# A change to a kernel

A Trainium2 kernel in Tile for eight cores. Each change is traced through the code before it is run; then its result is given, and at the end why.

## The inputs

From the reference program:

~~~python
kernel_name = 'mk_sandwich_d1_jaxref_r8_70da3d'
~~~

The reference program's inputs, by name, type and shape, before any split over the cores:

~~~text
L0_attn_x: bfloat16 [4, 512, 256]
L0_attn_Wqkv: bfloat16 [256, 768]
L0_attn_Wlr: bfloat16 [256, 12]
L0_attn_Wm: bfloat16 [256, 4]
L0_attn_bm: bfloat16 [4]
L0_attn_Ws: bfloat16 [256, 4]
L0_attn_bs: bfloat16 [4]
L0_attn_Wo: bfloat16 [256, 256]
L0_attn_w0: bfloat16 [4, 64, 64]
L0_attn_w1: bfloat16 [4, 64, 64]
L0_attn_w2: bfloat16 [4, 64, 64]
L0_attn_o_norm_g: bfloat16 [64]
L0_attn_qk_scale: bfloat16 [256, 2]
L0_attn_qk_offset: bfloat16 [256, 2]
L0_ffn_proj1: bfloat16 [1024, 256]
L0_ffn_proj1_bias: bfloat16 [1024]
L0_ffn_proj2: bfloat16 [256, 1024]
L0_ffn_proj2_bias: bfloat16 [256]
L0_ffn_gate_w: bfloat16 [256, 8]
~~~

## The kernel

This version passes the check below. Lines that stand in the diff are not repeated here, as marked.

~~~python
import math
import ml_dtypes
import numpy as np
import concourse.bass as bass
from concourse import mybir
F32, F16, BF16 = mybir.dt.float32, mybir.dt.float16, mybir.dt.bfloat16
ALU = mybir.AluOpType
ACT = mybir.ActivationFunctionType
AX = mybir.AxisListType
NS = [
    (4.0848, -6.8946, 2.927),
    (3.9505, -6.3029, 2.6377),
    (3.7418, -5.5913, 2.3037),
    (2.8769, -3.1427, 1.2046),
    (2.8366, -3.0525, 1.2012),
# ... lines 16 to 21 stand in the diff
        "L0_attn_x": (("core_a", "core_b"), None, None),
        "L0_attn_Wlr": (None, h),
        "L0_attn_Wm": (None, h),
        "L0_attn_bm": (h,),
        "L0_attn_Ws": (None, h),
        "L0_attn_bs": (h,),
        "L0_attn_w0": (h, None, None),
        "L0_attn_w1": (h, None, None),
        "L0_attn_w2": (h, None, None),
        "L0_attn_qk_scale": (h, None),
        "L0_attn_qk_offset": (h, None),
    }
def kernel(tc, ins, outs):
    nc = tc.nc
    pe, dve, act, pool, sp = nc.tensor, nc.vector, nc.scalar, nc.gpsimd, nc.sync
# ... lines 37 to 43 stand in the diff
    sel = np.zeros((128, 64))
# ... lines 45 to 140 stand in the diff
            dve.bn_stats(st[0:p], src)
            mv = WK.tile([128, 2], F32, name="ln_mv")
# ... lines 143 to 426 stand in the diff
                    mm(pa[:], wq[:, kb, k * 128 : (k + 1) * 128], xnT[:, kb, :], start=(kb == 0), stop=(kb == 1))
                act.activation(aqT[:, k, :], pa[:], ACT.Identity, scale=qsc[:, k : k + 1], bias=qsc[:, 2 + k : 3 + k])
            for c in range(4):
                w0 = 128 if c == 0 else 0
                pS = PS.tile([128, 256], F32, name="pS", tag="m")
                mm(pS[:, w0:256], aqT[:, 0, c * 128 : (c + 1) * 128],
                   aqT[:, 1, c * 128 - 128 + w0 : (c + 1) * 128], start=True, stop=False)
                mm(pS[:, w0:256], ident_b, amask[:, w0:256], start=False, stop=True)
                mx = WK.tile([128, 1], F32, name="amx")
                dve.tensor_reduce(mx[:], pS[:, w0:256], AX.X, ALU.max, negate=True)
                pr = WK.tile([128, 256], F16, name="apr")
                rsum = WK.tile([128, 1], F32, name="ars")
                act.activation(pr[:, w0:256], pS[:, w0:256], ACT.Exp, bias=mx[:], accum_out=rsum[:])
                ri = WK.tile([128, 1], F32, name="ari")
                dve.reciprocal(ri[:], rsum[:])
                tp = PS.tile([128, 2, 128], F16, name="atp", tag="m")
                ks = [1] if c == 0 else [0, 1]
                for k in ks:
                    pe.transpose(tp[:, k, :], pr[:, k * 128 : (k + 1) * 128], ident_h)
                prT = WK.tile([128, 2, 128], F16, name="aprT")
                act.activation(prT[:, ks[0] : 2, :], tp[:, ks[0] : 2, :], ACT.Copy)
                pv = PS.tile([128, 128], F32, name="apv", tag="m")
                for k in ks:
                    mm(pv[:], prT[:, k, :], vraw[:, c - 1 + k, :], start=(k == ks[0]), stop=(k == 1))
                at = P1.tile([128, 128], F32, name=f"att{c}")
                act.activation(at[:], pv[:], ACT.Copy, scale=ri[:])
                att.append(at)
        p1T = P1.tile([128, 2, 1024], BF16, name="p1T")
        p2T = P1.tile([128, 8, 256], BF16, name="p2T")
        def ffn_weights():
            for b in range(8):
                tp = PS.tile([128, 2, 128], BF16, name="f1tp", tag="m")
                for k in range(2):
                    pe.transpose(tp[:, k, :], p1n[:, b, k * 128 : (k + 1) * 128], ident_b)
                nc.any.tensor_copy(p1T[:, :, b * 128 : (b + 1) * 128], tp[:])
            for b in range(8):
                tp = PS.tile([128, 2, 128], BF16, name="f2tp", tag="m")
                for k in range(2):
# ... lines 465 to 471 stand in the diff
                nc.any.tensor_copy(xres[:, 2 * k : 2 * k + 2, :].rearrange("p a b -> p (a b)"), px[:])
        fin = P1.tile([64, 4, 256], BF16, name="fin")
        alls = [P1.tile([64, 8, 256], BF16, name=f"all{c}") for c in range(4)]
        def ffn(c):
            o = WK.tile([128, 128], BF16, name="o")
            dve.tensor_tensor(o[:], ttt[c][:], att[c][:], ALU.add)
            rv = P1.tile([128, 128], BF16, name=f"rv{c}")
            with tc.collective(replica_groups=GROUPS, shared_outs=[rv[:]], sems=1) as cc:
                inc = cc.remote_dma_broadcast_einops(
                    rv[:], o[:], remote_sem=cc.sems[0], rearrange="R (S i) d -> S (R i) d"
                )
                cc.wait_inc(cc.sems[0], inc, acquire=[rv[:]])
            tp = PS.tile([128, 128], BF16, name="rtp", tag="m")
            pe.transpose(tp[:], rv[:], ident_b)
            oT = WK.tile([128, 2, 4, 16], BF16, name="oT")
            dve.tensor_copy(oT[:], tp[:].rearrange("p (b h i) -> p h b i", b=4, h=2))
            py = PS.tile([64, 256], F32, name="py", tag="m")
            for k in range(2):
                mm(py[:], oT[:, k, :, :].rearrange("p b i -> p (b i)"), wo[:, k, :], start=(k == 0), stop=(k == 1))
            y = WK.tile([64, 256], F32, name="y")
            ln(py[:], y[:], 64)
            x1 = WK.tile([64, 256], F32, name="x1")
            dve.tensor_tensor(x1[:], y[:], xres[:, c, :], ALU.add)
            x2 = WK.tile([64, 256], BF16, name="x2")
            ln(x1[:], x2[:], 64)
            tp = PS.tile([128, 2, 64], BF16, name="x2tp", tag="m")
            for k in range(2):
                pe.transpose(tp[:, k, :], x2[:, k * 128 : (k + 1) * 128], ident_b[0:64, 0:64])
            x2T = WK.tile([128, 2, 64], BF16, name="x2T")
            dve.tensor_copy(x2T[:], tp[:])
            phh = PS.tile([128, 8, 64], F32, name="phh", tag="m")
            for b in range(8):
                mm(phh[:, b, :], b1r[:, b * 128 : (b + 1) * 128], e0[:, 0:64], start=True, stop=False)
                for k in range(2):
                    mm(phh[:, b, :], p1T[:, k, b * 128 : (b + 1) * 128], x2T[:, k, :], start=False, stop=(k == 1))
# ... lines 507 to 513 stand in the diff
            ln(pf[:], y2[:], 64)
            dve.tensor_tensor(fin[:, c, :], y2[:], x1[:], ALU.add)
            with tc.collective(replica_groups=GROUPS, shared_outs=[alls[c][:]], sems=1) as cc:
                inc = cc.remote_dma_broadcast_einops(
                    alls[c][:], fin[:, c, :], remote_sem=cc.sems[0], repeat="R p f -> S p R f"
                )
                cc.wait_inc(cc.sems[0], inc, acquire=[alls[c][:]])
            dst = out.rearrange("b (c s i) e -> c b i s e", c=4, s=8)
            for b_ in range(4):
# ... lines 523 to 539 stand in the diff
~~~

## The check

Each version is built for the chip and then run in the instruction-level simulator with its race detector on. The run must end, and the outputs must be finite and agree with the reference within bounds. A version can fail by a data race, a semaphore race, a deadlock, NaN or inf, wrong values, a read of memory that it has not written, or a refusal by the build. The simulator fills memory that was never written with NaN and refuses most reads of bytes that still belong to an earlier tile. Tile gives a tile its slot at its first write; tiles of one tag take their slots in the order in which the code first writes them, while other ready work may be reordered; a deadlock over slots is found when the kernel is built. The race detector takes semaphore waits and drains, with what follows from them, as order. Queue order serves between TensorE's matmuls and transposes, except in the row-tile case below; on another engine it does not order a compute instruction's write after an earlier compute instruction's read, whatever the distance. It also counts as data races, when nothing orders them, two engines on one PSUM bank and 32-partition quadrant, reads included; two matmuls from different row tiles of one tiling mode into one bank and quadrant; and two Pool instructions in which different Q7 cores both read or both write the same 16 partitions, the cores being counted from each operand's start partition. A wait on an engine's compute instruction covers its earlier compute instructions. Most reads of SBUF or PSUM bytes last written under another tensor's name are refused, padding included.

## Change 1, to the kernel above

~~~diff
--- before.py
+++ after.py
@@ -16,6 +16,9 @@
 ]
 LR_INV = float(0.01 + np.log(-np.expm1(-0.01)))
 GROUPS = [list(range(8))]
+ORDER = (1, 2, 0)
+SLOT = {1: 0, 2: 1, 0: 2}
+US = (slice(0, 64), slice(64, 128))
 def input_shard_spec():
     h = "hbm"
     return {
@@ -37,7 +40,7 @@
     I = {k[3:]: v[tuple(slice(None) for _ in v.shape)] for k, v in ins.items()}
     out = outs[0]
     eye = np.eye(128)
-    bd = np.kron(np.eye(2), np.ones((64, 64)))
+    est = np.concatenate([np.eye(64), np.eye(64)], 0)
     qi = np.arange(128)[:, None]
     kj = np.arange(128)[None, :]
     am = np.concatenate([np.where(kj >= qi, 0, -1e30), np.where(kj <= qi, 0, -1e30)], 1)
@@ -45,96 +48,93 @@
     for b_ in range(4):
         for i in range(16):
             sel[b_ * 32 + i, b_ * 16 + i] = 1
-    cb_np = np.concatenate([eye, am, sel], 1).astype(ml_dtypes.bfloat16)
-    ch_np = np.concatenate(
-        [eye] + [(a / c) * eye for a, b, c in NS[1:]] + [(b / c) * eye for a, b, c in NS[1:]], 1
-    ).astype(np.float16)
-    cf_np = np.concatenate([bd, NS[0][0] * eye], 1).astype(np.float32)
+    e0_np = np.zeros((128, 128))
+    e0_np[0] = 1
+    br_np = np.zeros((128, 6))
+    br_np[0] = LR_INV
+    cb_np = np.concatenate([eye, est, e0_np, br_np, np.zeros((128, 4)), am, sel], 1).astype(ml_dtypes.bfloat16)
+    ch_np = np.concatenate([eye] + [(b / c) * est for a, b, c in NS[1:]], 1).astype(np.float16)
+    cf_np = np.concatenate([a * est for a, b, c in NS] + [np.ones((128, 64))], 1).astype(np.float32)
     cb_d = nc.inline_tensor(cb_np, name="const_b")
     ch_d = nc.inline_tensor(ch_np, name="const_h")
     cf_d = nc.inline_tensor(cf_np, name="const_f")
     def mm(o, l, r, start=True, stop=True):
         return pe.matmul(o, l, r, start=start, stop=stop)
+    def mm2(o, l, r, start=True, stop=True):
+        for s in US:
+            mm(o[s, :], l[s, :], r[s, :], start=start, stop=stop)
     with (
         tc.sbuf_pool(name="pers", bufs=1) as P1,
         tc.sbuf_pool(name="work", bufs=3) as WK,
-        tc.psum_pool(name="ps", bufs=2) as PS,
+        tc.psum_pool(name="ps", bufs=4) as PS,
     ):
         h = sp.partition_id() % 2
         xb = P1.tile([128, 4, 256], BF16, name="xb")
         wq = P1.tile([128, 2, 394], BF16, name="wq")
+        ch = P1.tile([128, 384], F16, name="ch")
+        cb = P1.tile([128, 650], BF16, name="cb")
+        cf = P1.tile([128, 384], F32, name="cf")
+        wst = P1.tile([128, 3, 64], BF16, name="wst")
+        wo = P1.tile([128, 2, 256], BF16, name="wo")
+        qks = P1.tile([128, 4], BF16, name="qks")
+        gbc = P1.tile([128, 64], BF16, name="gbc")
+        p1n = P1.tile([128, 8, 256], BF16, name="p1n")
+        p2n = P1.tile([128, 2, 1024], BF16, name="p2n")
+        bias = P1.tile([128, 1280], BF16, name="bias")
+        halfs = P1.tile([128, 8], F32, name="halfs")
+        onesc = P1.tile([128, 1], F16, name="onesc")
         xsrc = I["attn_x"][0].rearrange("(c p) e -> p c e", p=128)
+        wsrc = I["attn_Wqkv"].rearrange("(k p) (t f) -> p k t f", p=128, t=3)
         sp.dma_start(out=xb[:, 0, :], in_=xsrc[:, 0, :])
         act.dma_start(out=xb[:, 1:4, :], in_=xsrc[:, 1:4, :])
-        wsrc = I["attn_Wqkv"].rearrange("(k p) (t f) -> p k t f", p=128, t=3)
         for k in range(2):
             sp.dma_start(
                 out=wq[:, k, 0:384].rearrange("p (t f) -> p t f", t=3),
                 in_=wsrc[:, k, :, bass.ds(h * 128, 128)],
             )
-        ch = P1.tile([128, 9 * 128], F16, name="ch")
         pool.dma_start(out=ch[:], in_=ch_d[:])
+        pool.dma_start(out=cb[:], in_=cb_d[:])
         for nm, lo, n in (("attn_Wlr", 384, 6), ("attn_Wm", 390, 2), ("attn_Ws", 392, 2)):
-            pool.dma_start(
-                out=wq[:, :, lo : lo + n],
-                in_=I[nm].rearrange("(k p) f -> p k f", p=128),
-            )
-        cb = P1.tile([128, 448], BF16, name="cb")
-        pool.dma_start(out=cb[:], in_=cb_d[:])
-        cf = P1.tile([128, 256], F32, name="cf")
+            pool.dma_start(out=wq[:, :, lo : lo + n], in_=I[nm].rearrange("(k p) f -> p k f", p=128))
+        for j, nm in ((0, "attn_w0"), (2, "attn_w2"), (1, "attn_w1")):
+            sp.dma_start(out=wst[:, j, :], in_=I[nm].rearrange("u r c -> (u r) c"))
+        ident_h, ident_b, est_b, e0 = ch[:, 0:128], cb[:, 0:128], cb[:, 128:192], cb[:, 192:320]
+        brow = cb[:, 320:330]
+        amask = cb[:, 330:586]
+        selb = cb[:, 586:650]
+        aI = lambda i: cf[:, i * 64 : (i + 1) * 64]
+        ones_f = cf[:, 320:384]
+        bI = lambda i: ch[:, 128 + (i - 1) * 64 : 128 + i * 64]
+        b1r, b2r = bias[:, 0:1024], bias[:, 1024:1280]
+        pool.memset(halfs[:, 0:4], 0.5)
+        pool.memset(halfs[:, 4:8], -0.5)
+        sp.dma_start(out=brow[0:1, 6:8], in_=I["attn_bm"].unsqueeze(0))
+        sp.dma_start(out=brow[0:1, 8:10], in_=I["attn_bs"].unsqueeze(0))
         sp.dma_start(out=cf[:], in_=cf_d[:])
-        ident_h, ident_b = ch[:, 0:128], cb[:, 0:128]
-        amask = cb[:, 128:384]
-        selb = cb[:, 384:448]
-        maskf, aI0 = cf[:, 0:128], cf[:, 128:256]
-        aI = lambda i: ch[:, i * 128 : (i + 1) * 128]
-        bI = lambda i: ch[:, (4 + i) * 128 : (5 + i) * 128]
-        brow = P1.tile([128, 394], BF16, name="brow")
-        pool.memset(brow[:], 0.0)
-        pool.memset(brow[0:1, 384:390], LR_INV)
-        e0 = P1.tile([128, 128], BF16, name="e0")
-        pool.memset(e0[:], 0.0)
-        pool.memset(e0[0:1, :], 1.0)
-        pool.dma_start(out=brow[0:1, 390:392], in_=I["attn_bm"].unsqueeze(0))
-        pool.dma_start(out=brow[0:1, 392:394], in_=I["attn_bs"].unsqueeze(0))
-        wst = P1.tile([128, 3, 64], BF16, name="wst")
-        for j, nm in enumerate(("attn_w0", "attn_w1", "attn_w2")):
-            sp.dma_start(out=wst[:, j, :], in_=I[nm].rearrange("u r c -> (u r) c"))
-        wo = P1.tile([128, 2, 256], BF16, name="wo")
-        sp.dma_start(out=wo[:], in_=I["attn_Wo"].rearrange("(k p) f -> p k f", p=128))
-        qks = P1.tile([128, 4], BF16, name="qks")
         sp.dma_start(out=qks[:, 0:2], in_=I["attn_qk_scale"])
         sp.dma_start(out=qks[:, 2:4], in_=I["attn_qk_offset"])
-        gbc = P1.tile([128, 64], BF16, name="gbc")
         sp.dma_start(out=gbc[:], in_=I["attn_o_norm_g"].partition_broadcast(128))
-        p1n = P1.tile([128, 8, 256], BF16, name="p1n")
-        act.dma_start(out=p1n[:], in_=I["ffn_proj1"].rearrange("(b p) e -> p b e", p=128))
-        p2n = P1.tile([128, 2, 1024], BF16, name="p2n")
-        act.dma_start(out=p2n[:], in_=I["ffn_proj2"].rearrange("(b p) e -> p b e", p=128))
-        b1r = P1.tile([128, 1024], BF16, name="b1r")
-        pool.memset(b1r[:], 0.0)
+        sp.dma_start(out=wo[:], in_=I["attn_Wo"].rearrange("(k p) f -> p k f", p=128))
+        sp.dma_start(out=p1n[:], in_=I["ffn_proj1"].rearrange("(b p) e -> p b e", p=128))
+        sp.dma_start(out=p2n[:], in_=I["ffn_proj2"].rearrange("(b p) e -> p b e", p=128))
+        WTs, W1bs = [], []
+        for v in range(2):
+            t0 = P1.tile([128, 128], BF16, name=f"wT0_{v}")
+            t2 = P1.tile([128, 128], BF16, name=f"wT2_{v}")
+            t1 = P1.tile([128, 128], BF16, name=f"w1b_{v}")
+            for t in (t0, t2, t1):
+                dve.memset(t[:], 0.0)
+            WTs.append({0: t0, 2: t2})
+            W1bs.append(t1)
+        dve.memset(onesc[:], 1.0 / 128)
+        dve.memset(bias[:], 0.0)
         sp.dma_start(out=b1r[0:1, :], in_=I["ffn_proj1_bias"].unsqueeze(0))
-        b2r = P1.tile([128, 256], BF16, name="b2r")
-        pool.memset(b2r[:], 0.0)
         sp.dma_start(out=b2r[0:1, :], in_=I["ffn_proj2_bias"].unsqueeze(0))
-        halfs = P1.tile([128, 8], F32, name="halfs")
-        pool.memset(halfs[:, 0:4], 0.5)
-        pool.memset(halfs[:, 4:8], -0.5)
-        onesc = P1.tile([128, 1], F16, name="onesc")
-        pool.memset(onesc[:], 1.0 / 128)
         def rstd(var_ap, eps, n=1, p=128):
             v = WK.tile([128, n], F32, name="rs_v")
             dve.tensor_scalar(v[0:p], var_ap, eps, None, ALU.add)
             r = WK.tile([128, n], F32, name="rs_r")
             pool.tensor_tensor(r[0:p], v[0:p], halfs[0:p, 4 : 4 + n], ALU.pow)
-            return r
-        def inv_norm(ss_ap, eps, n=1):
-            t = WK.tile([128, n], F32, name="in_t")
-            pool.tensor_tensor(t[:], ss_ap, halfs[:, 0:n], ALU.pow)
-            u = WK.tile([128, n], F32, name="in_u")
-            dve.tensor_scalar(u[:], t[:], eps, None, ALU.add)
-            r = WK.tile([128, n], F32, name="in_r")
-            dve.reciprocal(r[:], u[:])
             return r
         def ln(src, dst, p):
             st = WK.tile([128, 6], F32, name="ln_st")
@@ -143,284 +143,318 @@
             dve.bn_aggr(mv[0:p], st[0:p])
             r = rstd(mv[0:p, 1:2], 1e-5, 1, p)
             dve.tensor_scalar(dst, src, mv[0:p, 0:1], r[0:p, 0:1], ALU.subtract, ALU.mult)
-        xr = P1.tile([128, 1024], BF16, name="xr")
-        with tc.collective(replica_groups=GROUPS, shared_outs=[xr[:]], sems=1) as cc:
-            inc = cc.remote_dma_broadcast_einops(
-                xr[:], xb[:].rearrange("p c e -> p (c e)"), remote_sem=cc.sems[0], rearrange="R (S i) f -> S (R i) f"
-            )
-            cc.wait_inc(cc.sems[0], inc, acquire=[xr[:]])
-        Wm, Wn, WT, nrm = [], [], [], []
-        for j in range(3):
-            wn = P1.tile([128, 128], BF16, name=f"wn{j}")
-            pool.memset(wn[:], 0.0)
-            pool.tensor_copy(wn[0:64, 0:64], wst[0:64, j, :])
-            pool.tensor_copy(wn[64:128, 64:128], wst[64:128, j, :])
-            wmj = P1.tile([128, 128], F32, name=f"wm{j}")
-            pool.tensor_copy(wmj[:], wn[:])
-            Wn.append(wn)
-            Wm.append(wmj)
-            nrm.append(P1.tile([128, 1], F32, name=f"nrm{j}"))
-        WT = [P1.tile([128, 128], BF16, name=f"wT{j}") for j in range(3)]
-        W1g = P1.tile([128, 2, 128], BF16, name="w1g")
-        def w_transposes():
-            for j in range(3):
-                tp = PS.tile([128, 128], BF16, name="wtp", tag=f"c{j}")
-                pe.transpose(tp[:], Wn[j][:], ident_b)
-                if j == 1:
-                    act.activation(W1g[:, 0, :], tp[:], ACT.Copy)
-                    dve.tensor_tensor(
-                        W1g[:, 1, :].rearrange("p (u o) -> p u o", u=2),
-                        tp[:].rearrange("p (u o) -> p u o", u=2),
-                        gbc[:].unsqueeze(1).to_broadcast([128, 2, 64]),
-                        ALU.mult,
-                    )
-                elif j == 0:
-                    act.activation(WT[j][:], tp[:], ACT.Copy)
-                else:
-                    dve.tensor_copy(WT[j][:], tp[:])
-        w_transposes()
-        sqs = WK.tile([128, 3], F32, name="sqs")
-        for j in range(3):
-            junk = WK.tile([128, 64], F32, name="junk64")
-            act.activation(junk[:], wst[:, j, :], ACT.Square, accum_out=sqs[:, j : j + 1])
-        for j in range(3):
-            pool.tensor_tensor(nrm[j][:], sqs[:, j : j + 1], halfs[:, 0:1], ALU.pow)
+        cbank = [PS.tile([128, 8, 64], F32, name=f"cb{j}", tag=f"c{j}", bufs=1) for j in range(3)]
+        kbank = PS.tile([128, 4, 128], F32, name="kbank", tag="k", bufs=1)
+        turn = [0, 0, 0]
+        def chain_ps(j):
+            turn[j] = (turn[j] + 1) % 8
+            return cbank[j][:, turn[j], :]
+        def bc2(ap):
+            return ap.rearrange("p (u d) -> p u d", u=2)
         xnT = P1.tile([128, 2, 512], F16, name="xnT")
-        qkvT, kq, sm = [], [], []
         vraw = P1.tile([128, 4, 128], F16, name="vraw")
         smt = P1.tile([128, 4, 10], F32, name="smt")
-        for c in range(4):
+        qkvT = [P1.tile([128, 3, 128], F16, name=f"qT{c}") for c in range(4)]
+        kv = [P1.tile([128, 256], F16, name=f"kv{c}") for c in range(4)]
+        def l2(z, fac_t, n, dst, tag):
+            sq = WK.tile([128, 64 * n], F32, name=f"sq{tag}")
+            act.activation(sq[:], z, ACT.Square)
+            ss = WK.tile([128, n], F32, name=f"ss{tag}")
+            dve.tensor_reduce(ss[:], sq[:].rearrange("p (g d) -> p g d", g=n), AX.X, ALU.add)
+            t = WK.tile([128, n], F32, name=f"l2t{tag}")
+            pool.tensor_tensor(t[:], ss[:], halfs[:, 0:n], ALU.pow)
+            dve.tensor_scalar(t[:], t[:], 2e-5, None, ALU.add)
+            dve.reciprocal(fac_t[:, 0:n], t[:])
+        def project(c):
             xn = WK.tile([128, 256], F16, name="xn")
             ln(xb[:, c, :], xn[:], 128)
             tp = PS.tile([128, 2, 128], F16, name="xtp", tag="m")
             for k in range(2):
                 pe.transpose(tp[:, k, :], xn[:, k * 128 : (k + 1) * 128], ident_h)
             act.activation(xnT[:, :, c * 128 : (c + 1) * 128], tp[:], ACT.Copy)
+            xc = lambda k: xnT[:, k, c * 128 : (c + 1) * 128]
             pq = PS.tile([128, 394], F32, name="pq", tag="m")
             for k in range(2):
-                mm(pq[:], xnT[:, k, c * 128 : (c + 1) * 128], wq[:, k, :], start=(k == 0), stop=False)
-            mm(pq[:], e0[:], brow[:], start=False, stop=True)
-            th = WK.tile([128, 384], F32, name="th")
-            act.activation(th[:], pq[:, 0:384], ACT.Tanh, scale=0.5)
-            z = WK.tile([128, 384], F32, name="z")
-            dve.scalar_tensor_tensor(z[:], th[:], 1.0, pq[:, 0:384], ALU.add, ALU.mult)
-            act.activation(vraw[:, c, :], pq[:, 256:384], ACT.Copy)
-            dve.tensor_copy(smt[:, c, :], pq[:, 384:394])
-            sq = WK.tile([128, 256], F32, name="sq")
-            act.activation(sq[:], z[:, 0:256], ACT.Square)
-            ss = WK.tile([128, 4], F32, name="ss")
-            dve.tensor_reduce(ss[:], sq[:].rearrange("p (g d) -> p g d", g=4), AX.X, ALU.add)
-            fac = WK.tile([128, 6], F32, name="fac")
-            t = WK.tile([128, 4], F32, name="l2t")
-            pool.tensor_tensor(t[:], ss[:], halfs[:, 0:4], ALU.pow)
-            dve.tensor_scalar(t[:], t[:], 2e-5, None, ALU.add)
-            dve.reciprocal(fac[:, 0:4], t[:])
-            dve.memset(fac[:, 4:6], 0.5)
-            qk = P1.tile([128, 384], F16, name=f"qk{c}")
+                mm(pq[:, 0:256], xc(k), wq[:, k, 128:384], start=(k == 0), stop=(k == 1))
+            th = WK.tile([128, 256], F32, name="th")
+            act.activation(th[:], pq[:, 0:256], ACT.Tanh, scale=0.5)
+            z = WK.tile([128, 256], F32, name="z")
+            dve.scalar_tensor_tensor(z[:], th[:], 1.0, pq[:, 0:256], ALU.add, ALU.mult)
+            fac = WK.tile([128, 4], F32, name="fac")
+            dve.memset(fac[:, 2:4], 0.5)
+            l2(z[:, 0:128], fac, 2, None, "k")
             dve.tensor_tensor(
-                qk[:].rearrange("p (g d) -> p g d", g=6),
-                z[:].rearrange("p (g d) -> p g d", g=6),
-                fac[:].unsqueeze(2).to_broadcast([128, 6, 64]),
+                kv[c][:].rearrange("p (g d) -> p g d", g=4),
+                z[:].rearrange("p (g d) -> p g d", g=4),
+                fac[:].unsqueeze(2).to_broadcast([128, 4, 64]),
                 ALU.mult,
             )
-            kq.append(qk)
-            tp = PS.tile([128, 3, 128], F16, name="qtp", tag="m")
-            for k in range(3):
-                pe.transpose(tp[:, k, :], qk[:, k * 128 : (k + 1) * 128], ident_h)
-            qT = P1.tile([128, 3, 128], F16, name=f"qT{c}")
-            act.activation(qT[:], tp[:], ACT.Copy)
-            qkvT.append(qT)
-        zl = smt[:, :, 0:6]
-        az = WK.tile([128, 4, 6], F32, name="az")
-        act.activation(az[:], zl, ACT.Abs)
-        ex = WK.tile([128, 4, 6], F32, name="ex")
-        act.activation(ex[:], az[:], ACT.Exp, scale=-1.0)
-        lx = WK.tile([128, 4, 6], F32, name="lx")
-        act.activation(lx[:], ex[:], ACT.Ln, bias=1.0)
+            tp = PS.tile([128, 2, 128], F16, name="qtp", tag="m")
+            for k in range(2):
+                pe.transpose(tp[:, k, :], kv[c][:, k * 128 : (k + 1) * 128], ident_h)
+            act.activation(qkvT[c][:, 1:3, :], tp[:], ACT.Copy)
+            ps = PS.tile([128, 10], F32, name="psm", tag="m")
+            for k in range(2):
+                mm(ps[:], xc(k), wq[:, k, 384:394], start=(k == 0), stop=False)
+            mm(ps[:], e0, brow, start=False, stop=True)
+            dve.tensor_copy(smt[:, c, :], ps[:])
+            act.activation(vraw[:, c, :], pq[:, 128:256], ACT.Copy)
+        def project_q(c):
+            pq = PS.tile([128, 128], F32, name="pqq", tag="m")
+            for k in range(2):
+                mm(pq[:], xnT[:, k, c * 128 : (c + 1) * 128], wq[:, k, 0:128], start=(k == 0), stop=(k == 1))
+            th = WK.tile([128, 128], F32, name="thq")
+            act.activation(th[:], pq[:], ACT.Tanh, scale=0.5)
+            z = WK.tile([128, 128], F32, name="zq")
+            dve.scalar_tensor_tensor(z[:], th[:], 1.0, pq[:], ALU.add, ALU.mult)
+            fac = WK.tile([128, 2], F32, name="facq")
+            l2(z[:], fac, 2, None, "q")
+            qn = WK.tile([128, 128], F16, name="qn")
+            dve.tensor_tensor(bc2(qn[:]), bc2(z[:]), fac[:].unsqueeze(2).to_broadcast([128, 2, 64]), ALU.mult)
+            tp = PS.tile([128, 128], F16, name="qqtp", tag="m")
+            pe.transpose(tp[:], qn[:], ident_h)
+            dve.tensor_copy(qkvT[c][:, 0, :], tp[:])
         lr = P1.tile([128, 4, 6], F32, name="lr")
-        dve.scalar_tensor_tensor(lr[:], zl, 0.0, lx[:], ALU.max, ALU.add)
-        tms = WK.tile([128, 4, 4], F32, name="tms")
-        act.activation(tms[:], smt[:, :, 6:10], ACT.Tanh, scale=0.5)
-        mom = P1.tile([128, 4, 2], F16, name="mom")
-        dve.tensor_scalar(mom[:], tms[:, :, 0:2], 0.5, 0.5, ALU.mult, ALU.add)
+        mmb = P1.tile([128, 4], F32, name="mmb")
         scl = P1.tile([128, 4, 2], F32, name="scl")
-        scl2 = WK.tile([128, 4, 2], F32, name="scl2")
-        dve.tensor_scalar(scl2[:], tms[:, :, 2:4], 0.5, 0.5, ALU.mult, ALU.add)
-        dve.tensor_tensor(scl[:], scl2[:], smt[:, :, 8:10], ALU.mult)
-        mmb = P1.tile([128, 4], F32, name="mmb")
-        pmm = PS.tile([128, 4], F32, name="pmm", tag="m")
-        momx = P1.tile([128, 4, 2, 64], F16, name="momx")
-        pool.tensor_copy(momx[:], mom[:].unsqueeze(3).to_broadcast([128, 4, 2, 64]))
-        for c in range(4):
-            mm(pmm[:, c : c + 1], momx[:, c, :, :].rearrange("p u o -> p (u o)"), onesc[:])
-        dve.tensor_copy(mmb[:], pmm[:])
-        rs_o = [None] * 4
+        kls = [[P1.tile([128, 128], F16, name=f"kl{c}_{j}") for j in range(3)] for c in range(3)]
+        def rates(c0, c1):
+            n = c1 - c0
+            zl = smt[:, c0:c1, 0:6]
+            az = WK.tile([128, n, 6], F32, name=f"az{n}")
+            act.activation(az[:], zl, ACT.Abs)
+            ex = WK.tile([128, n, 6], F32, name=f"ex{n}")
+            act.activation(ex[:], az[:], ACT.Exp, scale=-1.0)
+            lx = WK.tile([128, n, 6], F32, name=f"lx{n}")
+            act.activation(lx[:], ex[:], ACT.Ln, bias=1.0)
+            dve.scalar_tensor_tensor(lr[:, c0:c1, :], zl, 0.0, lx[:], ALU.max, ALU.add)
+        def gates(c0, c1):
+            n = c1 - c0
+            tms = WK.tile([128, n, 4], F32, name=f"tms{n}")
+            act.activation(tms[:], smt[:, c0:c1, 6:10], ACT.Tanh, scale=0.5)
+            scl2 = WK.tile([128, n, 2], F32, name=f"scl2{n}")
+            dve.tensor_scalar(scl2[:], tms[:, :, 2:4], 0.5, 0.5, ALU.mult, ALU.add)
+            dve.tensor_tensor(scl[:, c0:c1, :], scl2[:], smt[:, c0:c1, 8:10], ALU.mult)
+            if c0 == 0:
+                return
+            mom = WK.tile([128, n, 2], F32, name=f"mom{n}")
+            dve.tensor_scalar(mom[:], tms[:, :, 0:2], 0.5, 0.5, ALU.mult, ALU.add)
+            momx = WK.tile([128, n, 2, 64], F16, name=f"momx{n}")
+            dve.tensor_copy(momx[:], mom[:].unsqueeze(3).to_broadcast([128, n, 2, 64]))
+            pmm = PS.tile([128, 4], F32, name="pmm", tag="m")
+            for c in range(c0, c1):
+                mm(pmm[:, c : c + 1], momx[:, c - c0, :, :].rearrange("p u o -> p (u o)"), onesc[:])
+            dve.tensor_copy(mmb[:, c0:c1], pmm[:, c0:c1])
+        def weighted(c):
+            for j, (src, f) in ((1, (128, 0.5)), (2, (0, 0.5)), (0, (0, 0.25))):
+                l = WK.tile([128, 2], F32, name=f"lrw{j}")
+                pool.tensor_scalar(l[:], lr[:, c, j::3], f, 0.0, ALU.mult, ALU.add)
+                pool.tensor_tensor(
+                    bc2(kls[c][j][:]),
+                    bc2(kv[c][:, src : src + 128]),
+                    l[:].unsqueeze(2).to_broadcast([128, 2, 64]),
+                    ALU.mult,
+                )
+        nrm = P1.tile([128, 3], F32, name="nrm")
+        Wm = {j: wst[:, j, :] for j in range(3)}
+        W1g = [P1.tile([128, 2, 128], BF16, name=f"w1g{v}") for v in range(2)]
+        def place_T(v, j, wn):
+            tp = chain_ps(j)
+            mm2(tp, wn, est_b)
+            dve.tensor_copy(WTs[v % 2][j][0:64, 0:64], tp[0:64, :])
+            act.activation(WTs[v % 2][j][64:128, 64:128], tp[64:128, :], ACT.Copy)
+        def out_weights(v):
+            tp = PS.tile([128, 128], BF16, name="w1tp", tag="m")
+            pe.transpose(tp[:], W1bs[v % 2][:], ident_b)
+            act.activation(W1g[v % 2][:, 0, :], tp[:], ACT.Copy)
+            dve.tensor_tensor(
+                bc2(W1g[v % 2][:, 1, :]), bc2(tp[:]), gbc[:].unsqueeze(1).to_broadcast([128, 2, 64]), ALU.mult
+            )
+        def init_weights():
+            for j in (0, 2):
+                place_T(0, j, wst[:, j, :])
+            for s in US:
+                pool.tensor_copy(W1bs[0][s, s], wst[s, 1, :])
+        def init_norms():
+            sqs = WK.tile([128, 3], F32, name="sqs")
+            for j in range(3):
+                junk = WK.tile([128, 64], F32, name="junk64")
+                act.activation(junk[:], wst[:, j, :], ACT.Square, accum_out=sqs[:, SLOT[j] : SLOT[j] + 1])
+            pool.tensor_tensor(nrm[:], sqs[:], halfs[:, 0:3], ALU.pow)
+        Gp, GTp = {}, {}
+        def update(c):
+            v = c % 2
+            qT = qkvT[c]
+            pk = kbank
+            mm(pk[:, 0, :], qT[:, 1, :], WTs[v][0][:])
+            mm(pk[:, 1, :], qT[:, 1, :], WTs[v][2][:])
+            mm(pk[:, 2, :], qT[:, 2, :], W1bs[v][:])
+            th = WK.tile([128, 128], F16, name="gth")
+            act.activation(th[:], pk[:, 0, :], ACT.Tanh, scale=0.5)
+            hd = WK.tile([128, 2, 128], F16, name="ghb")
+            act.activation(hd[:], pk[:, 1:3, :], ACT.Copy)
+            hb, dh = hd[:, 0, :], hd[:, 1, :]
+            sg2 = WK.tile([128, 128], F16, name="gsg")
+            dve.scalar_tensor_tensor(sg2[:], th[:], 1.0, pk[:, 0, :], ALU.add, ALU.mult)
+            omt = WK.tile([128, 128], F16, name="gomt")
+            pool.tensor_scalar(omt[:], th[:], -1.0, 1.0, ALU.mult, ALU.add)
+            hid2 = WK.tile([128, 128], F16, name="ghid")
+            dve.tensor_tensor(hid2[:], sg2[:], hb, ALU.mult)
+            t = WK.tile([128, 128], F16, name="gt")
+            pool.tensor_tensor(t[:], hb, dh, ALU.mult)
+            dhb2 = WK.tile([128, 128], F16, name="gdhb")
+            dve.tensor_tensor(dhb2[:], sg2[:], dh, ALU.mult)
+            q1 = WK.tile([128, 128], F16, name="gq1")
+            dve.scalar_tensor_tensor(q1[:], sg2[:], -2.0, omt[:], ALU.add, ALU.mult)
+            dg4 = WK.tile([128, 128], F16, name="gdg")
+            dve.scalar_tensor_tensor(dg4[:], q1[:], 4.0, t[:], ALU.add, ALU.mult)
+            left = [dg4, kls[c][1], dhb2]
+            right = [kls[c][0], hid2, kls[c][2]]
+            ssp = WK.tile([128, 3], F32, name="ssp")
+            S = {}
+            for j in ORDER:
+                gT = chain_ps(j)
+                g = chain_ps(j)
+                for s in US:
+                    mm(gT[s, :], right[j][:, s], left[j][:, s])
+                for s in US:
+                    mm(g[s, :], left[j][:, s], right[j][:, s])
+                zb = P1.tile([128, 64], BF16, name=f"zb{j}_{v}")
+                G = P1.tile([128, 64], F32, name=f"G{j}_{v}")
+                if c == 0:
+                    dve.tensor_copy(zb[:], gT[:])
+                    act.activation(G[:], g[:], ACT.Copy)
+                else:
+                    m = mmb[:, c : c + 1]
+                    dve.scalar_tensor_tensor(zb[:], GTp[j][:], m, gT[:], ALU.mult, ALU.add)
+                    dve.scalar_tensor_tensor(G[:], Gp[j][:], m, g[:], ALU.mult, ALU.add)
+                GTp[j], Gp[j] = zb, G
+                junk = WK.tile([128, 64], F32, name="gjunk")
+                act.activation(junk[:], zb[:], ACT.Square, accum_out=ssp[:, SLOT[j] : SLOT[j] + 1])
+                S[j] = dict(Z=zb)
+            for lo, hi in ((0, 2), (2, 3)):
+                n = hi - lo
+                pn = kbank[:, 3, 0:2] if lo == 0 else kbank[:, 3, 64:66]
+                mm2(pn[:, 0:n], ones_f, ssp[:, lo:hi])
+                ss = WK.tile([128, n], F32, name=f"ssg{n}")
+                dve.tensor_copy(ss[:], pn[:, 0:n])
+                t1 = WK.tile([128, n], F32, name=f"nt{n}")
+                pool.tensor_tensor(t1[:], ss[:], halfs[:, 0:n], ALU.pow)
+                u = WK.tile([128, n], F32, name=f"nu{n}")
+                dve.tensor_scalar(u[:], t1[:], 1e-7, None, ALU.add)
+                s_ = WK.tile([128, n], F32, name=f"s{n}")
+                dve.reciprocal(s_[:], u[:])
+                a, b, cc_ = NS[0]
+                bs2 = WK.tile([128, n], F32, name=f"bs2{n}")
+                dve.scalar_tensor_tensor(bs2[:], s_[:], b, s_[:], ALU.mult, ALU.mult)
+                cs4 = WK.tile([128, n], F32, name=f"cs4{n}")
+                dve.scalar_tensor_tensor(cs4[:], bs2[:], cc_ / (b * b), bs2[:], ALU.mult, ALU.mult)
+                for j in ORDER:
+                    if lo <= SLOT[j] < hi:
+                        k = slice(SLOT[j] - lo, SLOT[j] - lo + 1)
+                        S[j].update(s=s_[:, k], bs2=bs2[:, k], cs4=cs4[:, k])
+            ssw = WK.tile([128, 3], F32, name="ssw")
+            wu = {}
+            for i in range(5):
+                a, b, cc_ = NS[i]
+                for j in ORDER:
+                    Z = S[j]["Z"]
+                    pA = chain_ps(j)
+                    mm2(pA, Z, Z)
+                    A = WK.tile([128, 64], F16 if i else BF16, name=f"A{j}{min(i, 1)}")
+                    act.activation(A[:], pA[:], ACT.Copy)
+                    S[j]["A"] = A
+                for j in ORDER:
+                    A = S[j]["A"]
+                    pB = chain_ps(j)
+                    Pm = WK.tile([128, 64], F16, name=f"P{j}")
+                    if i == 0:
+                        mm2(pB, A, A)
+                        tmp = WK.tile([128, 64], F32, name=f"tm{j}")
+                        dve.scalar_tensor_tensor(tmp[:], A[:], S[j]["bs2"], aI(0), ALU.mult, ALU.add)
+                        dve.scalar_tensor_tensor(Pm[:], pB[:], S[j]["cs4"], tmp[:], ALU.mult, ALU.add)
+                        X = WK.tile([128, 64], F16, name=f"X{j}")
+                        act.activation(X[:], Gp[j][:], ACT.Copy, scale=S[j]["s"])
+                        S[j]["X"] = X
+                    else:
+                        mm2(pB, A, A, stop=False)
+                        mm2(pB, A, bI(i), start=False)
+                        dve.scalar_tensor_tensor(Pm[:], pB[:], cc_, aI(i), ALU.mult, ALU.add)
+                    S[j]["P"] = Pm
+                for j in ORDER:
+                    Pm, X = S[j]["P"], S[j]["X"]
+                    if i < 4:
+                        pZ = chain_ps(j)
+                        mm2(pZ, X, Pm)
+                        Z2 = WK.tile([128, 64], F16, name=f"Z{j}")
+                        act.activation(Z2[:], pZ[:], ACT.Copy)
+                        pX = chain_ps(j)
+                        mm2(pX, Pm, X)
+                        X2 = WK.tile([128, 64], F16, name=f"X{j}")
+                        dve.tensor_copy(X2[:], pX[:])
+                        S[j]["Z"], S[j]["X"] = Z2, X2
+                    else:
+                        pX = chain_ps(j)
+                        mm2(pX, Pm, X)
+                        wu[j] = WK.tile([128, 64], F32, name=f"wu{j}")
+                        dve.tensor_tensor(wu[j][:], pX[:], Wm[j], ALU.add)
+                        junk = WK.tile([128, 64], F32, name="wjunk")
+                        act.activation(junk[:], wu[j][:], ACT.Square, accum_out=ssw[:, SLOT[j] : SLOT[j] + 1])
+            t3 = WK.tile([128, 3], F32, name="wt3")
+            pool.tensor_tensor(t3[:], ssw[:], halfs[:, 0:3], ALU.pow)
+            u3 = WK.tile([128, 3], F32, name="wu3")
+            dve.tensor_scalar(u3[:], t3[:], 1e-5, None, ALU.add)
+            r3 = WK.tile([128, 3], F32, name="wr3")
+            dve.reciprocal(r3[:], u3[:])
+            sl = lambda j: slice(SLOT[j], SLOT[j] + 1)
+            v1 = (c + 1) % 2
+            for j in (0, 2):
+                wn = WK.tile([128, 64], BF16, name=f"wn{j}")
+                dve.tensor_scalar(wn[:], wu[j][:], r3[:, sl(j)], nrm[:, sl(j)], ALU.mult, ALU.mult)
+                place_T(c + 1, j, wn)
+            for s in US:
+                pool.tensor_scalar(W1bs[v1][s, s], wu[1][s, :], r3[s, sl(1)], nrm[s, sl(1)], ALU.mult, ALU.mult)
+            for j in range(3):
+                if c < 2:
+                    w = P1.tile([128, 64], F32, name=f"wm{j}_{c}")
+                    with tc.high_priority(-3000):
+                        pool.tensor_scalar(w[:], wu[j][:], r3[:, sl(j)], nrm[:, sl(j)], ALU.mult, ALU.mult)
+                    Wm[j] = w[:]
         ttt = [None] * 4
         def ttt_out(c):
+            v = c % 2
             qT = qkvT[c][:, 0, :]
             pg = PS.tile([128, 256], F32, name="pog", tag="m")
-            mm(pg[:, 0:128], WT[0][:], qT)
-            mm(pg[:, 128:256], WT[2][:], qT)
+            mm(pg[:, 0:128], WTs[v][0][:], qT)
+            mm(pg[:, 128:256], WTs[v][2][:], qT)
             th = WK.tile([128, 128], F32, name="oth")
             act.activation(th[:], pg[:, 0:128], ACT.Tanh, scale=0.5)
             sg = WK.tile([128, 128], F32, name="osg")
             dve.scalar_tensor_tensor(sg[:], th[:], 1.0, pg[:, 0:128], ALU.add, ALU.mult)
             gh = WK.tile([128, 128], F16, name="ogh")
             dve.scalar_tensor_tensor(gh[:], sg[:], 0.5, pg[:, 128:256], ALU.mult, ALU.mult)
+            out_weights(c)
             po = PS.tile([128, 256], F32, name="po", tag="m")
-            mm(po[:], gh[:], W1g[:].rearrange("p a b -> p (a b)"))
+            mm(po[:], gh[:], W1g[v][:].rearrange("p a b -> p (a b)"))
             sq = WK.tile([128, 128], F32, name="osq")
             act.activation(sq[:], po[:, 0:128], ACT.Square)
             ss = WK.tile([128, 2], F32, name="oss")
-            dve.tensor_reduce(ss[:], sq[:].rearrange("p (g d) -> p g d", g=2), AX.X, ALU.add)
+            dve.tensor_reduce(ss[:], bc2(sq[:]), AX.X, ALU.add)
             dve.tensor_scalar(ss[:], ss[:], 1.0 / 64, 1e-5, ALU.mult, ALU.add)
             r = WK.tile([128, 2], F32, name="or")
             pool.tensor_tensor(r[:], ss[:], halfs[:, 4:6], ALU.pow)
             dve.tensor_tensor(r[:], r[:], scl[:, c, :], ALU.mult)
             to = P1.tile([128, 128], F32, name=f"ttt{c}")
             dve.tensor_tensor(
-                to[:].rearrange("p (g d) -> p g d", g=2),
-                po[:, 128:256].rearrange("p (g d) -> p g d", g=2),
-                r[:].unsqueeze(2).to_broadcast([128, 2, 64]),
-                ALU.mult,
+                bc2(to[:]), bc2(po[:, 128:256]), r[:].unsqueeze(2).to_broadcast([128, 2, 64]), ALU.mult
             )
-            return to
-        X0 = [P1.tile([128, 128], F16, name=f"X0_{j}") for j in range(3)]
-        invs = [P1.tile([128, 1], F32, name=f"nrmG{j}") for j in range(3)]
-        def copy_to(eng, dst, src, scale=None):
-            if eng == "a":
-                act.activation(dst, src, ACT.Copy, scale=1.0 if scale is None else scale)
-            elif scale is None:
-                dve.tensor_copy(dst, src)
-            else:
-                dve.tensor_scalar(dst, src, scale, None, ALU.mult)
-        EV = [
-            "aada",
-            "adad",
-            "daad",
-        ]
-        def update(c):
-            qT = qkvT[c]
-            pg = PS.tile([128, 128], F32, name="pg", tag="m")
-            mm(pg[:], qT[:, 1, :], WT[0][:])
-            ph = PS.tile([128, 256], F32, name="ph", tag="m")
-            mm(ph[:, 0:128], qT[:, 1, :], WT[2][:])
-            mm(ph[:, 128:256], qT[:, 2, :], Wn[1][:])
-            th = WK.tile([128, 128], F32, name="gth")
-            act.activation(th[:], pg[:], ACT.Tanh, scale=0.5)
-            hb = WK.tile([128, 128], F32, name="ghb")
-            act.activation(hb[:], ph[:, 0:128], ACT.Copy)
-            sg2 = WK.tile([128, 128], F32, name="gsg")
-            dve.scalar_tensor_tensor(sg2[:], th[:], 1.0, pg[:], ALU.add, ALU.mult)
-            omt = WK.tile([128, 128], F32, name="gomt")
-            pool.tensor_scalar(omt[:], th[:], -1.0, 1.0, ALU.mult, ALU.add)
-            hid2 = WK.tile([128, 128], BF16, name="ghid")
-            dve.tensor_tensor(hid2[:], sg2[:], hb[:], ALU.mult)
-            dhb2 = WK.tile([128, 128], BF16, name="gdhb")
-            dve.tensor_tensor(dhb2[:], sg2[:], ph[:, 128:256], ALU.mult)
-            t = WK.tile([128, 128], F32, name="gt")
-            dve.tensor_tensor(t[:], hb[:], ph[:, 128:256], ALU.mult)
-            q1 = WK.tile([128, 128], F32, name="gq1")
-            dve.scalar_tensor_tensor(q1[:], sg2[:], -2.0, omt[:], ALU.add, ALU.mult)
-            dg4 = WK.tile([128, 128], BF16, name="gdg")
-            dve.scalar_tensor_tensor(dg4[:], q1[:], 4.0, t[:], ALU.add, ALU.mult)
-            kl = []
-            for j, (src, f) in enumerate(((128, 0.25), (256, 0.5), (128, 0.5))):
-                l = WK.tile([128, 2], F32, name=f"lrw{j}")
-                pool.tensor_scalar(l[:], lr[:, c, j::3], f, 0.0, ALU.mult, ALU.add)
-                w = WK.tile([128, 128], BF16, name=f"kl{j}")
-                pool.tensor_tensor(
-                    w[:].rearrange("p (u d) -> p u d", u=2),
-                    kq[c][:, src : src + 128].rearrange("p (u d) -> p u d", u=2),
-                    l[:].unsqueeze(2).to_broadcast([128, 2, 64]),
-                    ALU.mult,
-                )
-                kl.append(w)
-            left = [dg4, kl[1], dhb2]
-            right = [kl[0], hid2, kl[2]]
-            state = {}
-            for j in (1, 2, 0):
-                gT = PS.tile([128, 128], F32, name="gT", tag=f"c{j}")
-                g = PS.tile([128, 128], F32, name="g", tag=f"c{j}")
-                if c > 0:
-                    dm = WK.tile([128, 128], BF16, name=f"dm{j}")
-                    sc = WK.tile([128, 1], F32, name=f"dms{j}")
-                    pool.tensor_tensor(sc[:], mmb[:, c : c + 1], invs[j][:], ALU.mult)
-                    pool.tensor_scalar(dm[:], ident_b, sc[:], 0.0, ALU.mult, ALU.add)
-                    mm(gT[:], X0[j][:], dm[:], start=True, stop=False)
-                    mm(g[:], dm[:], X0[j][:], start=True, stop=False)
-                mm(gT[:], right[j][:], left[j][:], start=(c == 0), stop=True)
-                mm(g[:], left[j][:], right[j][:], start=(c == 0), stop=True)
-                zb = WK.tile([128, 128], BF16, name=f"zb{j}")
-                dve.tensor_tensor(zb[:], gT[:], maskf, ALU.mult)
-                junk = WK.tile([128, 128], F32, name="gjunk")
-                ssp = WK.tile([128, 1], F32, name=f"ssp{j}")
-                act.activation(junk[:], zb[:], ACT.Square, accum_out=ssp[:])
-                pn = PS.tile([128, 1], F32, name="pn", tag="m")
-                mm(pn[:], maskf, ssp[:])
-                ss = WK.tile([128, 1], F32, name=f"ssg{j}")
-                dve.tensor_copy(ss[:], pn[:])
-                t1 = WK.tile([128, 1], F32, name=f"nt{j}")
-                pool.tensor_tensor(t1[:], ss[:], halfs[:, 0:1], ALU.pow)
-                dve.tensor_scalar(invs[j][:], t1[:], 1e-7, None, ALU.add)
-                s = WK.tile([128, 1], F32, name=f"s{j}")
-                dve.reciprocal(s[:], invs[j][:])
-                a, b, cc_ = NS[0]
-                bs2 = WK.tile([128, 1], F32, name=f"bs2{j}")
-                dve.tensor_scalar(bs2[:], s[:], s[:], b, ALU.mult, ALU.mult)
-                cs4 = WK.tile([128, 1], F32, name=f"cs4{j}")
-                dve.tensor_scalar(cs4[:], bs2[:], bs2[:], cc_ / (b * b), ALU.mult, ALU.mult)
-                dve.scalar_tensor_tensor(X0[j][:], g[:], s[:], maskf, ALU.mult, ALU.mult)
-                state[j] = dict(Z=zb, X=X0[j], s=s, bs2=bs2, cs4=cs4)
-            for i in range(5):
-                a, b, cc_ = NS[i]
-                for j in (1, 2, 0):
-                    S = state[j]
-                    ev = EV[j]
-                    pA = PS.tile([128, 128], F32, name="pA", tag=f"c{j}")
-                    mm(pA[:], S["Z"][:], S["Z"][:])
-                    A = WK.tile([128, 128], F16 if i else BF16, name=f"A{j}{min(i, 1)}")
-                    copy_to(ev[0], A[:], pA[:])
-                    pB = PS.tile([128, 128], F32, name="pB", tag=f"c{j}")
-                    Pm = WK.tile([128, 128], F16, name=f"P{j}")
-                    if i == 0:
-                        mm(pB[:], A[:], A[:])
-                        tmp = WK.tile([128, 128], F32, name=f"tm{j}")
-                        dve.scalar_tensor_tensor(tmp[:], A[:], S["bs2"][:], aI0, ALU.mult, ALU.add)
-                        dve.scalar_tensor_tensor(Pm[:], pB[:], S["cs4"][:], tmp[:], ALU.mult, ALU.add)
-                    else:
-                        mm(pB[:], ident_h, aI(i), start=True, stop=False)
-                        mm(pB[:], A[:], A[:], start=False, stop=False)
-                        mm(pB[:], A[:], bI(i), start=False, stop=True)
-                        copy_to(ev[1], Pm[:], pB[:], cc_)
-                    if i < 4:
-                        pZ = PS.tile([128, 128], F32, name="pZ", tag=f"c{j}")
-                        mm(pZ[:], S["X"][:], Pm[:])
-                        Z = WK.tile([128, 128], F16, name=f"Z{j}")
-                        copy_to(ev[2], Z[:], pZ[:])
-                        pX = PS.tile([128, 128], F32, name="pX", tag=f"c{j}")
-                        mm(pX[:], Pm[:], S["X"][:])
-                        X = WK.tile([128, 128], F16, name=f"X{j}")
-                        copy_to(ev[3], X[:], pX[:])
-                        S["Z"], S["X"] = Z, X
-                    else:
-                        pX = PS.tile([128, 128], F32, name="pX5", tag=f"c{j}")
-                        mm(pX[:], Pm[:], S["X"][:])
-                        wu = WK.tile([128, 128], F32, name=f"wu{j}")
-                        dve.tensor_tensor(wu[:], pX[:], Wm[j][:], ALU.add)
-                        junk = WK.tile([128, 128], F32, name="wjunk")
-                        ss = WK.tile([128, 1], F32, name=f"wss{j}")
-                        act.activation(junk[:], wu[:], ACT.Square, accum_out=ss[:])
-                        r = inv_norm(ss[:], 1e-5)
-                        dve.tensor_scalar(Wn[j][:], wu[:], r[:], nrm[j][:], ALU.mult, ALU.mult)
-                        pool.tensor_scalar(Wm[j][:], wu[:], r[:], nrm[j][:], ALU.mult, ALU.mult)
-            w_transposes()
+            ttt[c] = to
         att = []
         qsc = P1.tile([128, 4], F32, name="qsc")
-        dve.tensor_scalar(qsc[:, 0:4:2], qks[:, 0:4:2], 1.0 / math.sqrt(128.0), None, ALU.mult)
-        dve.tensor_copy(qsc[:, 1:4:2], qks[:, 1:4:2])
         aqT = P1.tile([128, 2, 512], F16, name="aqT")
         def attention():
+            dve.tensor_scalar(qsc[:, 0:4:2], qks[:, 0:4:2], 1.0 / math.sqrt(128.0), None, ALU.mult)
+            dve.tensor_copy(qsc[:, 1:4:2], qks[:, 1:4:2])
             for k in range(2):
                 pa = PS.tile([128, 512], F32, name="pa", tag="m")
                 for kb in range(2):
@@ -465,7 +499,14 @@
                     pe.transpose(tp[:, k, :], p2n[:, k, b * 128 : (b + 1) * 128], ident_b)
                 nc.any.tensor_copy(p2T[:, b, :], tp[:].rearrange("p k e -> p (k e)"))
         xres = P1.tile([64, 4, 256], F32, name="xres")
+        xr = P1.tile([128, 1024], BF16, name="xr")
         def residual():
+            with tc.collective(replica_groups=GROUPS, shared_outs=[xr[:]], sems=1) as cc:
+                inc = cc.remote_dma_broadcast_einops(
+                    xr[:], xb[:].rearrange("p c e -> p (c e)"), remote_sem=cc.sems[0],
+                    rearrange="R (S i) f -> S (R i) f",
+                )
+                cc.wait_inc(cc.sems[0], inc, acquire=[xr[:]])
             for k in range(2):
                 px = PS.tile([64, 512], F32, name="pxr", tag="m")
                 mm(px[:], selb, xr[:, k * 512 : (k + 1) * 512])
@@ -507,7 +548,7 @@
             hT = WK.tile([128, 8, 64], BF16, name="hT")
             act.activation(hT[:], phh[:], ACT.Gelu)
             pf = PS.tile([64, 256], F32, name="pf", tag="m")
-            mm(pf[:], e0[:, 0:64], b2r[:], start=True, stop=False)
+            mm(pf[:], e0[:, 0:64], b2r, start=True, stop=False)
             for b in range(8):
                 mm(pf[:], hT[:, b, :], p2T[:, b, :], start=False, stop=(b == 7))
             y2 = WK.tile([64, 256], F32, name="y2")
@@ -523,17 +564,36 @@
                 (sp if b_ % 2 else act).dma_start(
                     out=dst[c, b_], in_=alls[c][b_ * 16 : (b_ + 1) * 16, :, :]
                 )
-        ttt[0] = ttt_out(0)
-        update(0)
+        project(0)
+        init_weights()
+        rates(0, 1)
+        weighted(0)
+        init_norms()
+        with tc.high_priority(2000):
+            update(0)
+        project(1)
+        project(2)
+        project(3)
+        rates(1, 4)
+        weighted(1)
+        gates(0, 1)
+        gates(1, 4)
+        project_q(0)
+        ttt_out(0)
+        weighted(2)
         attention()
-        ttt[1] = ttt_out(1)
-        update(1)
+        for c in range(1, 4):
+            project_q(c)
+        with tc.high_priority(2000):
+            update(1)
         ffn_weights()
         residual()
+        ttt_out(1)
         ffn(0)
-        ttt[2] = ttt_out(2)
-        update(2)
+        with tc.high_priority(2000):
+            update(2)
+        ttt_out(2)
         ffn(1)
-        ttt[3] = ttt_out(3)
         ffn(2)
+        ttt_out(3)
         ffn(3)
~~~

### Trace

1. Diff in order.
- Constants: `ORDER`, `SLOT` (1→0, 2→1, 0→2), `US` (0:64, 64:128). `bd` is replaced by a stacked identity `est`.
- `cb_np` is 128+64+128+6+4+256+64 = 650 columns, `ch_np` 128+4·64 = 384, `cf_np` 5·64+64 = 384. `mm2` issues two 64-row matmuls.
- PSUM pool `bufs` goes from 2 to 4. Loads are reordered, `brow` and `e0` become views of `cb`, and `b1r`/`b2r` views of `bias`.
- `cbank` c0..c2 and `kbank` are fixed banks, with slices of `cbank` handed out by `chain_ps`.
- `project` is split from `project_q`; `rates`, `gates`, `weighted`, `place_T`, `out_weights` and `init_weights` are new.
- `update` works on 64-wide blocks, with `zb`/`G` kept for momentum. The `xr` collective moves into `residual`. The main order changes and gains priorities.

2. Does PSUM fit? `cbank` is 8·64·4 = 2048 bytes, three tags of one buffer; `kbank` is 4·128·4 = 2048, one buffer; tag "m" has four buffers, the widest `pa`, `px` and `phh` at 512·4 = 2048. That makes 3+1+4 = 8 banks, which is exactly the eight.

3. Do the `mm2` row tiles collide? For s=0:64 the contraction sits on rows 0-63 and the output on partitions 0-63, quadrants 0 and 1. For s=64:128 the output is in quadrants 2 and 3. The two row tiles of `mm2` never share a bank and quadrant. The `gT`/`g` matmuls contract over all 128 partitions, so they have a single row tile.

4. Can a `start` in a shared bank destroy an open group? The Trainium skill says `first_mm` clears the bits over the whole bank in the written quadrants. The only multi-matmul group in `cbank` is `mm2(pB, A, A, stop=False)` then `mm2(pB, A, bI(i), start=False)`. Before it comes the copy of `pA`, after it the vector read of `pB`. Tile serializes accesses of two engines to one bank, so `pX` of the previous trip, its copy, `pA`, its copy and `pB` form a chain, and no foreign start enters. In `kbank` every group is one matmul, so clearing bits harms nothing. The `zb` and `G` reads at c==0, by Vector and Scalar, lie in one tile and are likewise serialized.

5. Do the indices and algebra hold? Trip i=0: `bs2` = b·s², `cs4` = bs2²·c/b² = c·s⁴, so `Pm` = aI + b s²A + c s⁴A². Trip 2: pB = A² + (b/c)A, times c, plus aI. Trip 4 produces `pX` and then `wu`. `bI(4)` ends at 128+256 = 384. Columns of `ssp`, `sqs` and `nrm` all go through `SLOT`; lo=0 covers j=1 and 2, lo=2 covers j=0. `kv` holds k at 0 and v at 128, and `weighted` uses v for j=1, k for j=2 and j=0 with the old factors. Momentum uses `mmb` columns 1..3, written by `gates(1, 4)`; c=0 takes the branch without it.

6. Is everything written before it is read? `WTs`/`W1bs` are zeroed, then their diagonal blocks are filled. `brow` columns 6:10 come from DMA over the constant. `bias` is zeroed, then row 0 loaded. `WTs[0]` is rewritten by `update(1)` after `ttt_out(0)` in program order, and `WTs[1]` by `update(2)` after `ttt_out(1)`. `zb{j}_0` is reallocated at c=2, after `update(1)` has made the last use of c=0's copy. No slot cycle shows: `update` takes no "m" tile.

7. Operand rules: each Vector instruction in `update` has at most one PSUM input. The Pool ones read SBUF only. `place_T` reads partitions 64-127 on Scalar into 64-127 of `WTs`. Matmul outputs are F32 and transposes keep their input dtype. All legal.

8. Which Q7 cores do the new Pool instructions use? At the end of `update`:
`pool.tensor_scalar(W1bs[v1][s, s], wu[1][s, :], r3[s, sl(1)], nrm[s, sl(1)], ALU.mult, ALU.mult)`.
For s = 64:128 the operands start at partition 64. Counting from the start, as the check does, core 0 takes 64-79, core 1 80-95, core 2 96-111 and core 3 112-127. Shortly after come
`pool.tensor_scalar(w[:], wu[j][:], r3[:, sl(j)], nrm[:, sl(j)], ALU.mult, ALU.mult)`
for j = 0, 1, 2, starting at partition 0, where core 4 takes 64-79 and so on. At j=1 both read exactly `wu[1][64:128, :]`, `r3` column 0 and `nrm` column 0, through different cores. Both instructions also write partitions 64-127.

9. Is there a wait between the two? The inputs of both come from Vector (`wu`, `r3`) and an early Pool `nrm`; those waits precede both. `w` is a fresh P1 tile, and the two only read common bytes, so no data dependency edge exists between them. The Trainium skill says consecutive Pool instructions are not a barrier between Q7 cores; program order on the queue therefore does not close it.

10. Could `tc.high_priority(-3000)` push `w` behind an ordering chain? A Pool instruction of `update(1)` such as `omt` waits on Scalar, which waited on the matmul reading `W1bs`; a `w` after that would be ordered. But priority only ranks ready work. `w` is ready as soon as `W1bs` is, and Pool may stand idle while TensorE and Scalar start the next update. The two then run adjacent. This happens for c=0 and again for c=1.

11. Does the same pattern occur earlier? `init_weights` runs `pool.tensor_copy(W1bs[0][s, s], wst[s, 1, :])` with s = 64:128, cores 0-3 on partitions 64-127. Near it on Pool stand the `pow` of `l2` and the instructions of `weighted(0)`, 128 partitions wide with cores 4-7 there. They wait on Vector and Scalar results that do not depend on that copy. The old code wrapped its half copies between `pool.memset(wn[:], 0.0)` and `pool.tensor_copy(wmj[:], wn[:])`, both tied by data to them. Those partners are removed and the new copy stands with none.

12. Weighing. Space, banks, row tiles, accumulation bits, algebra and lifetimes close. What stays open is Pool core ownership of partitions 64-127, first in `init_weights` and again at the end of `update(0)`, with no data dependency that separates the pairs. Several places offer such a pair. The forecast is a data race reported between two Pool instructions.

Verdict before the run: it fails with a data race (chance of passing: 27 in 100).

### Result

The version passed the check.

## Why change 1 passed

A near version was refused by the build:

~~~text
ValueError: Not enough space for pool "ps" with 36 kb per partition, max_allocated=0 in MemoryType.PSUM. There was 8 banks left
Pool allocated at kernel.py:81
~~~

From that version to this one (the hunks that bear on the fault; 4 others are left out):

~~~diff
--- before.py
+++ after.py
@@ -144,4 +144,10 @@
             r = rstd(mv[0:p, 1:2], 1e-5, 1, p)
             dve.tensor_scalar(dst, src, mv[0:p, 0:1], r[0:p, 0:1], ALU.subtract, ALU.mult)
+        cbank = [PS.tile([128, 8, 64], F32, name=f"cb{j}", tag=f"c{j}", bufs=1) for j in range(3)]
+        kbank = PS.tile([128, 4, 128], F32, name="kbank", tag="k", bufs=1)
+        turn = [0, 0, 0]
+        def chain_ps(j):
+            turn[j] = (turn[j] + 1) % 8
+            return cbank[j][:, turn[j], :]
         def bc2(ap):
             return ap.rearrange("p (u d) -> p u d", u=2)
@@ -254,5 +260,5 @@
         W1g = [P1.tile([128, 2, 128], BF16, name=f"w1g{v}") for v in range(2)]
         def place_T(v, j, wn):
-            tp = PS.tile([128, 64], F32, name="wtp", tag=f"c{j}")
+            tp = chain_ps(j)
             mm2(tp, wn, est_b)
             dve.tensor_copy(WTs[v % 2][j][0:64, 0:64], tp[0:64, :])
@@ -280,5 +286,5 @@
             v = c % 2
             qT = qkvT[c]
-            pk = PS.tile([128, 3, 128], F32, name="pk", tag="k", bufs=1)
+            pk = kbank
             mm(pk[:, 0, :], qT[:, 1, :], WTs[v][0][:])
             mm(pk[:, 1, :], qT[:, 1, :], WTs[v][2][:])
@@ -308,6 +314,6 @@
             S = {}
             for j in ORDER:
-                gT = PS.tile([128, 64], F32, name="gT", tag=f"c{j}")
-                g = PS.tile([128, 64], F32, name="g", tag=f"c{j}")
+                gT = chain_ps(j)
+                g = chain_ps(j)
                 for s in US:
                     mm(gT[s, :], right[j][:, s], left[j][:, s])
@@ -329,5 +335,5 @@
             for lo, hi in ((0, 2), (2, 3)):
                 n = hi - lo
-                pn = PS.tile([128, 2], F32, name="pn", tag="n", bufs=1)
+                pn = kbank[:, 3, 0:2] if lo == 0 else kbank[:, 3, 64:66]
                 mm2(pn[:, 0:n], ones_f, ssp[:, lo:hi])
                 ss = WK.tile([128, n], F32, name=f"ssg{n}")
~~~

The near version broke on PSUM space, because the pool default rises to `bufs=4`. Every tag without its own `bufs` then takes four banks. The passing version writes `tag=f"c{j}", bufs=1` for `cbank` and `tag="k", bufs=1` for `kbank`, so the count is 3 + 1 + 4 for tag "m" = 8 banks of 2 KiB, exactly the eight available.

The near version allocated `PS.tile([128, 64], F32, name="wtp", tag=f"c{j}")` with no `bufs`. Three c tags at four banks are 12, "k" is 1, "n" is 1 and "m" is 4: 18 banks, 36 KiB, which is the message's "36 kb" against "8 banks left". Each small tile is padded to a bank; that rule comes from the language, and the message confirms the total.

Sharing a bank also needs safe accumulation. The skill page on PSUM says a `first_mm` clears the whole bank in the written quadrants. `chain_ps` gives each chain its own bank, and the only open group, `mm2(pB, A, A, stop=False)` with `mm2(pB, A, bI(i), start=False)`, is preceded and followed by evacuations that Tile orders by bank.

On a chip. No chip run of this version is shown, and a pass in the simulator leaves that open.

The trace in hindsight. Steps 10 and 12 went wrong. Step 10 says "The two then run adjacent", which assumes Pool idles after the `W1bs` write. The printed `with tc.high_priority(-3000):` ranks `w` behind other ready work. Pool has such work in `weighted(1)` and `weighted(2)`, where `l[:]` is written and then read on Pool. If Tile puts a wait there, it covers earlier Pool instructions, and `omt` also waits on work after the `W1bs` matmul. Which wait separated the pair is not printed. Priority is no guarantee; other schedules were not run.

Step 11 names partners that share partitions 64-127 with the half copy through other cores, which is what the check counts, but it does not show that the schedule leaves such a pair without a wait between them; the printed code does not settle that. The passing run reported no race at either place.

Step 2 counted the banks correctly and so closed the risk on which the near version failed. Step 5 is off in one detail: `update` runs only for c = 0, 1 and 2, so momentum reads `mmb` columns 1 and 2, not 1..3; the verdict does not turn on it.

To carry over. When a change raises a PSUM pool's default `bufs`, recount banks as tags times buffers, where each tile of at most 2 KiB a partition is padded to a bank, and look for tags that need their own `bufs`. Before forecasting a Pool core race, name the 16-partition blocks that different cores share and look for a Pool wait that the schedule would place between the two.
